# A change to a kernel

A Trainium2 kernel in Tile for eight cores. Each change is traced through the code before it is run; then its result is given, and at the end why.

## The reference

~~~python
import numpy as np
import jax
import jax.numpy as jnp
def _softmax(x, axis=-1):
    return jax.nn.softmax(x, axis=axis)
def _gelu(x):
    return jax.nn.gelu(x, approximate=True)
def _silu(x):
    return jax.nn.silu(x)
def _sigmoid(x):
    return jax.nn.sigmoid(x)
def _layernorm(x, axis=-1, eps=1e-5):
    m = jnp.mean(x, axis=axis, keepdims=True)
    v = jnp.var(x, axis=axis, keepdims=True)
    return (x - m) / jnp.sqrt(v + eps)
def _scatter_add(tgt, idx, src, axis=0):
    return tgt.at[idx].add(src)
def _segment_sum(src, seg, n):
    return jax.ops.segment_sum(src, seg, n)
kernel_name = 'mk_adj_preln_d2_adj_512_a17071'
def setup_float32(seed: int = 0):
    np.random.seed(seed)
    _w = jnp.asarray
    def _rec_inputs():
        import jax
        import jax.numpy as jnp
        _gk = jax.random.key(0)
        x = -0.0002928 + 1 * jax.random.normal(jax.random.fold_in(_gk, 1), (32, 512, 512), jnp.float32)
        _a = jax.random.bernoulli(jax.random.fold_in(_gk, 2), 0.015625, (512, 512))
        _a = jnp.logical_or(_a, jnp.eye(512, dtype=bool))
        _af = _a.astype(jnp.float32)
        adj = _af
        return x, adj
    x, adj = _rec_inputs()
    def _L0_gnn_setup():
        import jax, jax.numpy as jnp
        import numpy as np
        B, N, D = (4, 2048, 512)
        H, HD = (8, 64)
        key = jax.random.key(0)
        ks = jax.random.split(key, 6)
        x = jax.random.normal(ks[0], (B, N, D), dtype=jnp.float32)
        adj = (jax.random.uniform(ks[1], (N, N)) < 0.1).astype(jnp.float32)
        adj = jnp.maximum(adj, jnp.eye(N, dtype=jnp.float32))
        s = 0.02
        Wq = jax.random.normal(ks[2], (D, H * HD), dtype=jnp.float32) * s
        Wk = jax.random.normal(ks[3], (D, H * HD), dtype=jnp.float32) * s
        Wv = jax.random.normal(ks[4], (D, H * HD), dtype=jnp.float32) * s
        bq = jnp.zeros((H * HD,), dtype=jnp.float32)
        bk = jnp.zeros((H * HD,), dtype=jnp.float32)
        bv = jnp.zeros((H * HD,), dtype=jnp.float32)
        return {'x': x, 'adj': adj, 'Wq': Wq, 'bq': bq, 'Wk': Wk, 'bk': bk, 'Wv': Wv, 'bv': bv}
    _L0_gnn_all = _L0_gnn_setup()
    _L0_gnn_in = {k: v for k, v in _L0_gnn_all.items() if k in ('Wq', 'bq', 'Wk', 'bk', 'Wv', 'bv', )}
    del _L0_gnn_all
    def _L1_gnn_setup():
        import jax, jax.numpy as jnp
        import numpy as np
        B, N, F_IN, F_OUT = (16, 2048, 512, 512)
        key = jax.random.key(0)
        k1, k2, k3 = jax.random.split(key, 3)
        x = jax.random.normal(k1, (B, N, F_IN), dtype=jnp.float32)
        adj = jax.random.uniform(k2, (N, N), dtype=jnp.float32)
        bound = np.sqrt(6.0 / F_OUT)
        weight = jax.random.uniform(k3, (F_IN, F_OUT), dtype=jnp.float32, minval=-bound, maxval=bound)
        bias = jnp.zeros((F_OUT,), dtype=jnp.float32)
        return {'x': x, 'adj': adj, 'weight': weight, 'bias': bias}
    _L1_gnn_all = _L1_gnn_setup()
    _L1_gnn_in = {k: v for k, v in _L1_gnn_all.items() if k in ('weight', 'bias', )}
    del _L1_gnn_all
    return {
        "x": x,
        "adj": adj,
        "L0_gnn_Wq": _L0_gnn_in["Wq"],
        "L0_gnn_bq": _L0_gnn_in["bq"],
        "L0_gnn_Wk": _L0_gnn_in["Wk"],
        "L0_gnn_bk": _L0_gnn_in["bk"],
        "L0_gnn_Wv": _L0_gnn_in["Wv"],
        "L0_gnn_bv": _L0_gnn_in["bv"],
        "L1_gnn_weight": _L1_gnn_in["weight"],
        "L1_gnn_bias": _L1_gnn_in["bias"],
    }
def reference_float32(x, adj, L0_gnn_Wq, L0_gnn_bq, L0_gnn_Wk, L0_gnn_bk, L0_gnn_Wv, L0_gnn_bv, L1_gnn_weight, L1_gnn_bias):
    import jax
    import jax.numpy as jnp
    def _L0_gnn_ref(x, adj, Wq, bq, Wk, bk, Wv, bv):
        import jax, jax.numpy as jnp
        import numpy as np
        B, N, D = (4, 2048, 512)
        H, HD = (8, 64)
        b, n, _ = x.shape
        q = (x @ Wq + bq).reshape(b, n, H, HD)
        k = (x @ Wk + bk).reshape(b, n, H, HD)
        v = (x @ Wv + bv).reshape(b, n, H, HD)
        scores = jnp.einsum('bihd,bjhd->bhij', q, k) / jnp.sqrt(jnp.float32(HD))
        mask = jnp.where(adj == 0, jnp.float32(-1000000000.0), jnp.float32(0.0))
        scores = scores + mask[None, None, :, :]
        weights = jax.nn.softmax(scores, axis=-1)
        out = jnp.einsum('bhij,bjhd->bihd', weights, v)
        return out.reshape(b, n, H * HD)
    def _L1_gnn_ref(x, adj, weight, bias):
        import jax, jax.numpy as jnp
        import numpy as np
        B, N, F_IN, F_OUT = (16, 2048, 512, 512)
        deg = adj.sum(axis=1)
        deg_inv_sqrt = jnp.where(deg > 0, jax.lax.rsqrt(deg), 0.0)
        norm_adj = adj * deg_inv_sqrt[:, None] * deg_inv_sqrt[None, :]
        support = jnp.einsum('bni,io->bno', x, weight)
        output = jnp.einsum('nm,bmo->bno', norm_adj, support)
        return output + bias
    h = jnp.maximum(_layernorm(x, axis=-1), 0.0)
    x = x + _L0_gnn_ref(h, adj, L0_gnn_Wq, L0_gnn_bq, L0_gnn_Wk, L0_gnn_bk, L0_gnn_Wv, L0_gnn_bv)
    h = jnp.maximum(_layernorm(x, axis=-1), 0.0)
    x = x + _L1_gnn_ref(h, adj, L1_gnn_weight, L1_gnn_bias)
    return x
_drawn_inputs = setup_float32
def setup_float32(seed=0):
    import zlib
    import numpy as np
    out = dict(_drawn_inputs(seed))
    spreads = {'L0_gnn_bq': (0.0, 0.8),
     'L0_gnn_bk': (0.0, 0.8),
     'L0_gnn_bv': (0.0, 0.1),
     'L1_gnn_bias': (0.0, 0.1)}
    factors = {'L0_gnn_Wq': 8.0, 'L0_gnn_Wk': 8.0}
    for name, (base, spread) in spreads.items():
        noise = np.random.default_rng([zlib.crc32(name.encode()), seed]).standard_normal(out[name].shape)
        drawn = base * np.exp(spread * noise) if base else spread * noise
        out[name] = jnp.asarray(drawn.astype(out[name].dtype))
    for name, factor in factors.items():
        out[name] = (out[name] * factor).astype(out[name].dtype)
    return out
def setup_inputs():
    return {k: jnp.asarray(v).astype(jnp.bfloat16) for k, v in setup_float32(0).items()}
def reference(**inputs):
    out = reference_float32(**{k: v.astype(jnp.float32) for k, v in inputs.items()})
    return jax.tree.map(lambda v: v.astype(jnp.bfloat16), out)
~~~

## The kernel

This version passes the check below.

~~~python
from concourse import mybir
import concourse.bass as bass
from concourse import replica_groups as rg
from concourse.masks import make_identity
ACT = mybir.ActivationFunctionType
ALU = mybir.AluOpType
F32 = mybir.dt.float32
BF16 = mybir.dt.bfloat16
NB = 4
T = 4
D = 512
H = 8
HD = 64
VW = HD + 1
EPS = 1e-5
def input_shard_spec():
    return {"x": (("core_a", "core_b", "hbm"), None, None)}
def kernel(tc, ins, outs):
    nc = tc.nc
    out = outs[0]
    x = ins["x"]
    from contextlib import ExitStack
    with ExitStack() as st:
        const = st.enter_context(tc.tile_pool(name="const", bufs=1))
        work = st.enter_context(tc.tile_pool(name="work", bufs=2))
        small = st.enter_context(tc.tile_pool(name="small", bufs=4))
        psS = st.enter_context(tc.tile_pool(name="psS", bufs=2, space=bass.MemoryType.PSUM))
        psV = st.enter_context(tc.tile_pool(name="psV", bufs=1, space=bass.MemoryType.PSUM))
        psG = st.enter_context(tc.tile_pool(name="psG", bufs=3, space=bass.MemoryType.PSUM))
        xs = [const.tile([128, T, D], BF16, name=f"x{b}") for b in range(NB)]
        xv = [x[b].rearrange("(p i) d -> p i d", p=128) for b in range(NB)]
        wq = const.tile([128, 4, D], BF16, name="wq")
        wk = const.tile([128, 4, D], BF16, name="wk")
        wv = const.tile([128, 4, D], BF16, name="wv")
        wl = const.tile([128, 4, D], BF16, name="wl")
        adj = const.tile([128, T, D], BF16, name="adj")
        bqk = const.tile([128, 2, 4], BF16, name="bqk")
        bv = const.tile([128, D], BF16, name="bv")
        bl = const.tile([128, D], BF16, name="bl")
        wview = lambda k: ins[k].rearrange("(c p) o -> p c o", p=128)
        for i in range(T):
            eng = nc.sync if i % 2 == 0 else nc.scalar
            eng.dma_start(out=xs[0][:, i, :], in_=xv[0][:, i, :])
        with nc.allow_non_contiguous_dma("per-partition biases"):
            nc.scalar.dma_start(out=bqk[:, 0, :], in_=ins["L0_gnn_bq"].rearrange("(c p) -> p c", p=128))
            nc.scalar.dma_start(out=bqk[:, 1, :], in_=ins["L0_gnn_bk"].rearrange("(c p) -> p c", p=128))
        nc.sync.dma_start(out=wq[:], in_=wview("L0_gnn_Wq"))
        nc.sync.dma_start(out=wk[:], in_=wview("L0_gnn_Wk"))
        nc.sync.dma_start(out=adj[:], in_=ins["adj"].rearrange("(p i) m -> p i m", p=128))
        nc.sync.dma_start(out=wv[:], in_=wview("L0_gnn_Wv"))
        nc.sync.dma_start(out=bv[:], in_=ins["L0_gnn_bv"][:].partition_broadcast(128))
        nc.sync.dma_start(out=xs[1][:], in_=xv[1])
        nc.sync.dma_start(out=wl[:], in_=wview("L1_gnn_weight"))
        nc.sync.dma_start(out=bl[:], in_=ins["L1_gnn_bias"][:].partition_broadcast(128))
        nc.sync.dma_start(out=xs[2][:], in_=xv[2])
        nc.sync.dma_start(out=xs[3][:], in_=xv[3])
        ident = const.tile([128, 128], BF16, name="ident")
        make_identity(nc, ident[:])
        mhalf = const.tile([128, 4], F32, name="mhalf")
        nc.gpsimd.memset(mhalf[:], -0.5)
        vaug = [const.tile([128, T, H, VW], BF16, name=f"vaug{k}") for k in range(2)]
        for k in range(2):
            nc.gpsimd.memset(vaug[k][:, :, :, HD:VW], 1.0)
        adjT = const.tile([128, T, D], BF16, name="adjT")
        maskT = const.tile([128, T, D], BF16, name="maskT")
        dis = const.tile([128, T], F32, name="dis")
        rcp_all = const.tile([128, NB, T, H], F32, name="rcp_all")
        def layernorm_stats(src, i, mv, rstd):
            stats = small.tile([128, 6], F32, name="stats", bufs=8)
            nc.vector.bn_stats(stats[:], src[:, i, :])
            nc.vector.bn_aggr(mv[:, i, :], stats[:])
        def rsqrt(mv, rstd, sl):
            ve = small.tile([128, T], F32, name="ve")
            n = sl.stop - sl.start
            nc.vector.tensor_scalar(ve[:, 0:n], mv[:, sl, 1], EPS, None, op0=ALU.add)
            nc.gpsimd.tensor_tensor(rstd[:, sl], ve[:, 0:n], mhalf[:, 0:n], op=ALU.pow)
        hTs, QTs, KTs, x2s = {}, {}, {}, {}
        xns = {}
        def ln1(b):
            mv = small.tile([128, T, 2], F32, name="mv1")
            rstd = small.tile([128, T], F32, name="rstd1")
            xn = work.tile([128, T, D], BF16, name="xn")
            xns[b] = xn
            step = 1 if b == 0 else T
            for i0 in range(0, T, step):
                for i in range(i0, i0 + step):
                    layernorm_stats(xs[b], i, mv, rstd)
                rsqrt(mv, rstd, slice(i0, i0 + step))
                for i in range(i0, i0 + step):
                    nc.vector.tensor_scalar(xn[:, i, :], xs[b][:, i, :], mv[:, i, 0:1], rstd[:, i:i + 1],
                                            op0=ALU.subtract, op1=ALU.mult)
        def transp(b, half):
            if half == 0:
                hTs[b] = work.tile([128, 4, D], BF16, name="hT")
            ps = psG.tile([128, 2, D], BF16, name="psg")
            for c in range(2):
                for i in range(T):
                    dt = 2 * half + c
                    nc.tensor.transpose(ps[:, c, i * 128:(i + 1) * 128], xns[b][:, i, dt * 128:(dt + 1) * 128], ident[:])
            nc.scalar.activation(hTs[b][:, 2 * half:2 * half + 2, :], ps[:], ACT.Relu)
        def proj_qk(b, p, which):
            dst = QTs if which == 0 else KTs
            if p == 0:
                dst[b] = work.tile([128, 4, D], BF16, name="QT" if which == 0 else "KT")
            w = wq if which == 0 else wk
            ps = psG.tile([128, D], F32, name="psg")
            for c in range(4):
                nc.tensor.matmul(ps[:], w[:, c, p * 128:(p + 1) * 128], hTs[b][:, c, :], start=c == 0, stop=c == 3)
            if which == 0:
                nc.scalar.activation(dst[b][:, p, :], ps[:], ACT.Identity, bias=bqk[:, 0, p:p + 1])
            else:
                nc.vector.tensor_scalar(dst[b][:, p, :], ps[:], bqk[:, 1, p:p + 1], None, op0=ALU.add)
        def proj_v(b, j):
            ps = psG.tile([128, D], F32, name="psg")
            for c in range(4):
                nc.tensor.matmul(ps[:], hTs[b][:, c, j * 128:(j + 1) * 128], wv[:, c, :], start=c == 0, stop=c == 3)
            nc.scalar.copy(vaug[b % 2][:, j, :, 0:HD], ps[:].rearrange("p (h d) -> p h d", h=H))
        ws = {}
        def scores(b, p, g):
            if g == 0:
                ws[b, p] = work.tile([128, T, 2, D], BF16, name="w")
            w = ws[b, p]
            tiles = []
            for jj in range(2):
                j = 2 * g + jj
                ps = psS.tile([128, 2, D], F32, name="pss")
                for hh in range(2):
                    r = slice(64 * hh, 64 * hh + 64)
                    nc.tensor.matmul(ps[:, hh, :], KTs[b][r, p, j * 128:(j + 1) * 128], QTs[b][r, p, :], start=True, stop=True)
                tiles.append((j, ps))
            for j, ps in tiles:
                nc.scalar.activation(w[:, j, :, :], ps[:], ACT.Exp, scale=0.125)
                nc.vector.tensor_tensor(w[:, j, :, :], w[:, j, :, :],
                                        maskT[:, j, :].unsqueeze(1).to_broadcast([128, 2, D]), op=ALU.mult)
        def attend(b, p, half):
            if p == 0 and half == 0:
                x2s[b] = work.tile([128, T, D], BF16, name="x2", bufs=3)
            w = ws[b, p]
            ps = psV.tile([128, 2, 2, VW], F32, name="psv")
            for ii in range(2):
                i = 2 * half + ii
                for hh in range(2):
                    for j in range(T):
                        nc.tensor.matmul(ps[:, ii, hh, :], w[:, j, hh, i * 128:(i + 1) * 128],
                                         vaug[b % 2][:, j, 2 * p + hh, :], start=j == 0, stop=j == T - 1)
            rc = rcp_all[:, b, 2 * half:2 * half + 2, 2 * p:2 * p + 2]
            nc.vector.reciprocal(rc, ps[:, :, :, HD])
            o = x2s[b][:, 2 * half:2 * half + 2, p * 128:(p + 1) * 128].rearrange("p i (h d) -> p i h d", h=2)
            nc.vector.tensor_tensor(o, ps[:, :, :, 0:HD], rc.unsqueeze(3).to_broadcast([128, 2, 2, HD]), op=ALU.mult)
        xb1s, h2s, aTs = {}, {}, {}
        def resid1(b):
            xb1 = work.tile([128, T, D], BF16, name="xb1")
            nc.vector.tensor_tensor(xb1[:], xs[b][:], bv[:].unsqueeze(1).to_broadcast([128, T, D]), op=ALU.add)
            xb1s[b] = xb1
        def ln2(b):
            mv = small.tile([128, T, 2], F32, name="mv2")
            rstd = small.tile([128, T], F32, name="rstd2")
            nmr = small.tile([128, T], F32, name="nmr")
            h2 = work.tile([128, T, D], BF16, name="h2")
            h2s[b] = h2
            x2 = x2s[b]
            for i in range(T):
                nc.vector.tensor_tensor(x2[:, i, :], x2[:, i, :], xb1s[b][:, i, :], op=ALU.add)
                layernorm_stats(x2, i, mv, rstd)
            rsqrt(mv, rstd, slice(0, T))
            nc.vector.scalar_tensor_tensor(nmr[:], mv[:, :, 0], -1.0, rstd[:], op0=ALU.mult, op1=ALU.mult)
            for i in range(T):
                nc.scalar.activation(h2[:, i, :], x2[:, i, :], ACT.Relu, bias=nmr[:, i:i + 1], scale=rstd[:, i:i + 1])
            nc.vector.tensor_tensor(x2[:], x2[:], bl[:].unsqueeze(1).to_broadcast([128, T, D]), op=ALU.add)
        def agg(b, c):
            if c == 0:
                aTs[b] = work.tile([128, 4, D], BF16, name="aT")
            ps = psG.tile([128, D], F32, name="psg")
            for m in range(T):
                nc.tensor.matmul(ps[:], h2s[b][:, m, c * 128:(c + 1) * 128], adjT[:, m, :], start=m == 0, stop=m == T - 1)
            nc.scalar.copy(aTs[b][:, c, :], ps[:])
        outs_sb = {}
        def outp(b, i):
            if i == 0:
                outs_sb[b] = work.tile([128, T, D], BF16, name="osb", bufs=2)
            ps = psG.tile([128, D], F32, name="psg")
            for c in range(4):
                nc.tensor.matmul(ps[:], aTs[b][:, c, i * 128:(i + 1) * 128], wl[:, c, :], start=c == 0, stop=c == 3)
            nc.vector.scalar_tensor_tensor(outs_sb[b][:, i, :], ps[:], dis[:, i:i + 1], x2s[b][:, i, :],
                                           op0=ALU.mult, op1=ALU.add)
        ov = out.rearrange("(r b) (p i) d -> b p r i d", r=8, p=128)
        recv_pool = st.enter_context(tc.tile_pool(name="recv", bufs=1))
        dram_pool = st.enter_context(tc.tile_pool(name="recvd", bufs=1, space=bass.MemoryType.DRAM))
        last = recv_pool.tile([128, 7, T, D], BF16, name="last")
        early = [dram_pool.tile([7, 128, T * D], BF16, name=f"early{b}") for b in range(NB - 1)]
        CH = 2
        cc = st.enter_context(tc.collective(replica_groups=[list(range(8))], sems=NB - 1 + CH,
                                            shared_outs=[last[:]] + [e[:] for e in early]))
        def send(b, piece=None):
            osb = outs_sb[b]
            if piece is None:
                sl = slice(0, T)
                sem = cc.sems[b]
            else:
                sl = slice(piece * T // CH, (piece + 1) * T // CH)
                sem = cc.sems[NB - 1 + piece]
            nc.sync.dma_start(out=ov[b][:, 0, sl, :], in_=osb[:, sl, :])
            for arm in tc.SwitchCoreId([mybir.EngineType.Pool, mybir.EngineType.SP], n=128):
                base = arm.logical - arm.logical % 8
                phys = [rg.logical_to_physical_core_id(base + r, arm.node_id_4) for r in range(8)]
                r = arm.logical % 8
                if r:
                    to = rg.CoreAddress.from_physical(phys[0])
                    mask = rg.get_dma_mask_from_physical(phys[r], phys[0])
                    if piece is None:
                        dst = early[b][r - 1]
                        src = osb[:].rearrange("p i d -> p (i d)")
                    else:
                        dst, src = last[:, r - 1, sl, :], osb[:, sl, :]
                    cc.remote_dma(dst, src, remote_sem=sem, pid=to.pnc, routing_id=to.rid, dma_engine_mask=mask)
                else:
                    total = sum(bin(rg.get_dma_mask_from_physical(phys[q], phys[0])).count("1") for q in range(1, 8))
                    got = early[b][:] if piece is None else last[:]
                    if b == 0:
                        cc.wait_entry_barrier(synchronizes=[got])
                    cc.wait_inc(sem, total, acquire=[got])
                    if piece is None:
                        dst = out.rearrange("(r b) (p i) d -> b r p (i d)", r=8, p=128)[b][1:8]
                        nc.sync.dma_start(out=dst, in_=got)
                    else:
                        nc.sync.dma_start(out=ov[b][:, 1:8, sl, :], in_=last[:, :, sl, :])
        def adj_prep():
            deg = small.tile([128, T], F32, name="deg")
            pos = small.tile([128, T], F32, name="pos")
            for half in range(2):
                ps = psG.tile([128, 2, D], BF16, name="psg")
                for c in range(2):
                    j = 2 * half + c
                    cols = adj[:].rearrange("p i (q j) -> p i q j", j=T)
                    for i in range(T):
                        nc.tensor.transpose(ps[:, c, i * 128:(i + 1) * 128], cols[:, i, :, j], ident[:])
                nc.scalar.copy(adjT[:, 2 * half:2 * half + 2, :], ps[:])
            nc.vector.tensor_scalar(maskT[:], adjT[:], 0.0, None, op0=ALU.not_equal)
            nc.vector.tensor_reduce(deg[:], adj[:], axis=mybir.AxisListType.X, op=ALU.add)
            nc.vector.tensor_scalar(pos[:], deg[:], 0.0, None, op0=ALU.is_gt)
            nc.vector.tensor_scalar(deg[:], deg[:], 1e-30, None, op0=ALU.max)
            nc.gpsimd.tensor_tensor(dis[:], deg[:], mhalf[:], op=ALU.pow)
            nc.vector.tensor_tensor(dis[:], dis[:], pos[:], op=ALU.mult)
            for j in range(T):
                nc.vector.tensor_scalar(adjT[:, j, :], adjT[:, j, :], dis[:, j:j + 1], None, op0=ALU.mult)
        def p_pieces(b):
            r = [lambda: (ln1(b), transp(b, 0)), lambda: transp(b, 1)]
            for p in range(4):
                r += [lambda p=p: proj_qk(b, p, 0), lambda p=p: proj_qk(b, p, 1)]
                if p == 0:
                    r += [lambda j=j: proj_v(b, j) for j in range(T)]
            return r
        def l_pieces(b):
            r = [lambda c=c: agg(b, c) for c in range(4)]
            if b < NB - 1:
                return r + [lambda i=i: outp(b, i) for i in range(3)] + [lambda: (outp(b, 3), send(b))]
            n = T // CH
            return r + [lambda i=i: (outp(b, i), send(b, i // n) if i % n == n - 1 else None) for i in range(T)]
        with tc.manual_schedule(engines={mybir.EngineType.PE}):
            ln1(0)
            transp(0, 0)
            transp(0, 1)
            adj_prep()
            first = p_pieces(0)[2:]
            for f in first[:2]:
                f()
            rest0 = first[2:]
            for b in range(NB):
                fill = list(rest0)
                rest0 = []
                late = []
                if b + 1 < NB:
                    fill += p_pieces(b + 1)
                if b > 0:
                    fill += l_pieces(b - 1)
                if b == NB - 1:
                    late, fill = fill[-2:], fill[:-2]
                resid1(b)
                n = len(fill)
                done = 0
                for s in range(8):
                    p, g = s // 2, s % 2
                    need = 4 + 2 * p if b == 0 and p > 0 else 0
                    while done < need:
                        fill[done]()
                        done += 1
                    scores(b, p, g)
                    upto = max(done, n * (s + 1) // 8, 4 if b == 0 else 0)
                    if b == NB - 1:
                        upto = max(0, n * s // 7)
                    while done < upto:
                        fill[done]()
                        done += 1
                    if s >= 2:
                        attend(b, (s - 2) // 2, s % 2)
                for half in range(2):
                    attend(b, 3, half)
                ln2(b)
                for f in late:
                    f()
            for f in l_pieces(NB - 1):
                f()
~~~

## The check

Each version is built for the chip and then run in the instruction-level simulator with its race detector on. The run must end, and the outputs must be finite and agree with the reference within bounds. A version can fail by a data race, a semaphore race, a deadlock, NaN or inf, wrong values, a read of memory that it has not written, or a refusal by the build. The simulator fills memory that was never written with NaN and refuses most reads of bytes that still belong to an earlier tile. Tile gives a tile its slot at its first write; tiles of one tag take their slots in the order in which the code first writes them, while other ready work may be reordered; a deadlock over slots is found when the kernel is built.

## Change 1, to the kernel above

~~~diff
--- before.py
+++ after.py
@@ -41,11 +41,11 @@
         for i in range(T):
             eng = nc.sync if i % 2 == 0 else nc.scalar
             eng.dma_start(out=xs[0][:, i, :], in_=xv[0][:, i, :])
+        nc.sync.dma_start(out=wq[:], in_=wview("L0_gnn_Wq"))
+        nc.scalar.dma_start(out=wk[:], in_=wview("L0_gnn_Wk"))
         with nc.allow_non_contiguous_dma("per-partition biases"):
-            nc.scalar.dma_start(out=bqk[:, 0, :], in_=ins["L0_gnn_bq"].rearrange("(c p) -> p c", p=128))
-            nc.scalar.dma_start(out=bqk[:, 1, :], in_=ins["L0_gnn_bk"].rearrange("(c p) -> p c", p=128))
-        nc.sync.dma_start(out=wq[:], in_=wview("L0_gnn_Wq"))
-        nc.sync.dma_start(out=wk[:], in_=wview("L0_gnn_Wk"))
+            nc.sync.dma_start(out=bqk[:, 0, :], in_=ins["L0_gnn_bq"].rearrange("(c p) -> p c", p=128))
+            nc.sync.dma_start(out=bqk[:, 1, :], in_=ins["L0_gnn_bk"].rearrange("(c p) -> p c", p=128))
         nc.sync.dma_start(out=adj[:], in_=ins["adj"].rearrange("(p i) m -> p i m", p=128))
         nc.sync.dma_start(out=wv[:], in_=wview("L0_gnn_Wv"))
         nc.sync.dma_start(out=bv[:], in_=ins["L0_gnn_bv"][:].partition_broadcast(128))
@@ -65,30 +65,28 @@
         maskT = const.tile([128, T, D], BF16, name="maskT")
         dis = const.tile([128, T], F32, name="dis")
         rcp_all = const.tile([128, NB, T, H], F32, name="rcp_all")
-        def layernorm_stats(src, i, mv, rstd):
-            stats = small.tile([128, 6], F32, name="stats", bufs=8)
-            nc.vector.bn_stats(stats[:], src[:, i, :])
-            nc.vector.bn_aggr(mv[:, i, :], stats[:])
+        def stats(src, i, mv):
+            st6 = small.tile([128, 6], F32, name="st6", bufs=8)
+            nc.vector.bn_stats(st6[:], src[:, i, :])
+            nc.vector.bn_aggr(mv[:, i, :], st6[:])
         def rsqrt(mv, rstd, sl):
             ve = small.tile([128, T], F32, name="ve")
             n = sl.stop - sl.start
             nc.vector.tensor_scalar(ve[:, 0:n], mv[:, sl, 1], EPS, None, op0=ALU.add)
             nc.gpsimd.tensor_tensor(rstd[:, sl], ve[:, 0:n], mhalf[:, 0:n], op=ALU.pow)
         hTs, QTs, KTs, x2s = {}, {}, {}, {}
-        xns = {}
-        def ln1(b):
-            mv = small.tile([128, T, 2], F32, name="mv1")
-            rstd = small.tile([128, T], F32, name="rstd1")
-            xn = work.tile([128, T, D], BF16, name="xn")
-            xns[b] = xn
-            step = 1 if b == 0 else T
-            for i0 in range(0, T, step):
-                for i in range(i0, i0 + step):
-                    layernorm_stats(xs[b], i, mv, rstd)
-                rsqrt(mv, rstd, slice(i0, i0 + step))
-                for i in range(i0, i0 + step):
-                    nc.vector.tensor_scalar(xn[:, i, :], xs[b][:, i, :], mv[:, i, 0:1], rstd[:, i:i + 1],
-                                            op0=ALU.subtract, op1=ALU.mult)
+        xns, ln1s = {}, {}
+        def ln1_stats(b, i):
+            if i == 0:
+                ln1s[b] = (small.tile([128, T, 2], F32, name="mv1"), small.tile([128, T], F32, name="rstd1"))
+                xns[b] = work.tile([128, T, D], BF16, name="xn")
+            stats(xs[b], i, ln1s[b][0])
+        def ln1_rsqrt(b, i0, i1):
+            rsqrt(*ln1s[b], slice(i0, i1))
+        def ln1_apply(b, i):
+            mv, rstd = ln1s[b]
+            nc.vector.tensor_scalar(xns[b][:, i, :], xs[b][:, i, :], mv[:, i, 0:1], rstd[:, i:i + 1],
+                                    op0=ALU.subtract, op1=ALU.mult)
         def transp(b, half):
             if half == 0:
                 hTs[b] = work.tile([128, 4, D], BF16, name="hT")
@@ -106,8 +104,8 @@
             ps = psG.tile([128, D], F32, name="psg")
             for c in range(4):
                 nc.tensor.matmul(ps[:], w[:, c, p * 128:(p + 1) * 128], hTs[b][:, c, :], start=c == 0, stop=c == 3)
-            if which == 0:
-                nc.scalar.activation(dst[b][:, p, :], ps[:], ACT.Identity, bias=bqk[:, 0, p:p + 1])
+            if which == 0 or p % 2 == 0:
+                nc.scalar.activation(dst[b][:, p, :], ps[:], ACT.Identity, bias=bqk[:, which, p:p + 1])
             else:
                 nc.vector.tensor_scalar(dst[b][:, p, :], ps[:], bqk[:, 1, p:p + 1], None, op0=ALU.add)
         def proj_v(b, j):
@@ -152,21 +150,25 @@
             xb1 = work.tile([128, T, D], BF16, name="xb1")
             nc.vector.tensor_tensor(xb1[:], xs[b][:], bv[:].unsqueeze(1).to_broadcast([128, T, D]), op=ALU.add)
             xb1s[b] = xb1
-        def ln2(b):
-            mv = small.tile([128, T, 2], F32, name="mv2")
-            rstd = small.tile([128, T], F32, name="rstd2")
-            nmr = small.tile([128, T], F32, name="nmr")
-            h2 = work.tile([128, T, D], BF16, name="h2")
-            h2s[b] = h2
+        ln2s = {}
+        def ln2_stats(b, i):
+            if i == 0:
+                ln2s[b] = (small.tile([128, T, 2], F32, name="mv2"), small.tile([128, T], F32, name="rstd2"),
+                           small.tile([128, T], F32, name="nmr"))
+                h2s[b] = work.tile([128, T, D], BF16, name="h2")
             x2 = x2s[b]
-            for i in range(T):
-                nc.vector.tensor_tensor(x2[:, i, :], x2[:, i, :], xb1s[b][:, i, :], op=ALU.add)
-                layernorm_stats(x2, i, mv, rstd)
-            rsqrt(mv, rstd, slice(0, T))
-            nc.vector.scalar_tensor_tensor(nmr[:], mv[:, :, 0], -1.0, rstd[:], op0=ALU.mult, op1=ALU.mult)
-            for i in range(T):
-                nc.scalar.activation(h2[:, i, :], x2[:, i, :], ACT.Relu, bias=nmr[:, i:i + 1], scale=rstd[:, i:i + 1])
-            nc.vector.tensor_tensor(x2[:], x2[:], bl[:].unsqueeze(1).to_broadcast([128, T, D]), op=ALU.add)
+            nc.vector.tensor_tensor(x2[:, i, :], x2[:, i, :], xb1s[b][:, i, :], op=ALU.add)
+            stats(x2, i, ln2s[b][0])
+        def ln2_rsqrt(b, i0, i1):
+            rsqrt(ln2s[b][0], ln2s[b][1], slice(i0, i1))
+        def ln2_apply(b, i0, i1):
+            mv, rstd, nmr = ln2s[b]
+            sl = slice(i0, i1)
+            nc.vector.scalar_tensor_tensor(nmr[:, sl], mv[:, sl, 0], -1.0, rstd[:, sl], op0=ALU.mult, op1=ALU.mult)
+            for i in range(i0, i1):
+                nc.scalar.activation(h2s[b][:, i, :], x2s[b][:, i, :], ACT.Relu, bias=nmr[:, i:i + 1], scale=rstd[:, i:i + 1])
+        def ln2_bias(b):
+            nc.vector.tensor_tensor(x2s[b][:], x2s[b][:], bl[:].unsqueeze(1).to_broadcast([128, T, D]), op=ALU.add)
         def agg(b, c):
             if c == 0:
                 aTs[b] = work.tile([128, 4, D], BF16, name="aT")
@@ -174,6 +176,15 @@
             for m in range(T):
                 nc.tensor.matmul(ps[:], h2s[b][:, m, c * 128:(c + 1) * 128], adjT[:, m, :], start=m == 0, stop=m == T - 1)
             nc.scalar.copy(aTs[b][:, c, :], ps[:])
+        def agg_cols(b, i):
+            if i == 0:
+                aTs[b] = work.tile([128, 4, D], BF16, name="aT")
+            ps = psG.tile([128, 4, 128], F32, name="psg")
+            for c in range(4):
+                for m in range(T):
+                    nc.tensor.matmul(ps[:, c, :], h2s[b][:, m, c * 128:(c + 1) * 128], adjT[:, m, i * 128:(i + 1) * 128],
+                                     start=m == 0, stop=m == T - 1)
+            nc.scalar.copy(aTs[b][:, :, i * 128:(i + 1) * 128], ps[:])
         outs_sb = {}
         def outp(b, i):
             if i == 0:
@@ -188,7 +199,7 @@
         dram_pool = st.enter_context(tc.tile_pool(name="recvd", bufs=1, space=bass.MemoryType.DRAM))
         last = recv_pool.tile([128, 7, T, D], BF16, name="last")
         early = [dram_pool.tile([7, 128, T * D], BF16, name=f"early{b}") for b in range(NB - 1)]
-        CH = 2
+        CH = 4
         cc = st.enter_context(tc.collective(replica_groups=[list(range(8))], sems=NB - 1 + CH,
                                             shared_outs=[last[:]] + [e[:] for e in early]))
         def send(b, piece=None):
@@ -224,79 +235,111 @@
                         nc.sync.dma_start(out=dst, in_=got)
                     else:
                         nc.sync.dma_start(out=ov[b][:, 1:8, sl, :], in_=last[:, :, sl, :])
-        def adj_prep():
-            deg = small.tile([128, T], F32, name="deg")
-            pos = small.tile([128, T], F32, name="pos")
-            for half in range(2):
-                ps = psG.tile([128, 2, D], BF16, name="psg")
-                for c in range(2):
-                    j = 2 * half + c
-                    cols = adj[:].rearrange("p i (q j) -> p i q j", j=T)
-                    for i in range(T):
-                        nc.tensor.transpose(ps[:, c, i * 128:(i + 1) * 128], cols[:, i, :, j], ident[:])
-                nc.scalar.copy(adjT[:, 2 * half:2 * half + 2, :], ps[:])
-            nc.vector.tensor_scalar(maskT[:], adjT[:], 0.0, None, op0=ALU.not_equal)
+        deg = small.tile([128, T], F32, name="deg")
+        pos = small.tile([128, T], F32, name="pos")
+        def adj_transp(half):
+            ps = psG.tile([128, 2, D], BF16, name="psg")
+            cols = adj[:].rearrange("p i (q j) -> p i q j", j=T)
+            for c in range(2):
+                j = 2 * half + c
+                for i in range(T):
+                    nc.tensor.transpose(ps[:, c, i * 128:(i + 1) * 128], cols[:, i, :, j], ident[:])
+            sl = slice(2 * half, 2 * half + 2)
+            nc.scalar.copy(adjT[:, sl, :], ps[:])
+            nc.vector.tensor_scalar(maskT[:, sl, :], adjT[:, sl, :], 0.0, None, op0=ALU.not_equal)
+        def degrees():
             nc.vector.tensor_reduce(deg[:], adj[:], axis=mybir.AxisListType.X, op=ALU.add)
             nc.vector.tensor_scalar(pos[:], deg[:], 0.0, None, op0=ALU.is_gt)
             nc.vector.tensor_scalar(deg[:], deg[:], 1e-30, None, op0=ALU.max)
             nc.gpsimd.tensor_tensor(dis[:], deg[:], mhalf[:], op=ALU.pow)
+        def adj_scale():
             nc.vector.tensor_tensor(dis[:], dis[:], pos[:], op=ALU.mult)
             for j in range(T):
                 nc.vector.tensor_scalar(adjT[:, j, :], adjT[:, j, :], dis[:, j:j + 1], None, op0=ALU.mult)
         def p_pieces(b):
-            r = [lambda: (ln1(b), transp(b, 0)), lambda: transp(b, 1)]
-            for p in range(4):
-                r += [lambda p=p: proj_qk(b, p, 0), lambda p=p: proj_qk(b, p, 1)]
-                if p == 0:
-                    r += [lambda j=j: proj_v(b, j) for j in range(T)]
-            return r
+            qk = lambda p: [lambda: proj_qk(b, p, 0), lambda: proj_qk(b, p, 1)]
+            r = [lambda: transp(b, 0), lambda: transp(b, 1)] + qk(0)
+            r += [lambda j=j: proj_v(b, j) for j in range(T)]
+            return r + qk(1) + qk(2) + qk(3)
         def l_pieces(b):
             r = [lambda c=c: agg(b, c) for c in range(4)]
-            if b < NB - 1:
-                return r + [lambda i=i: outp(b, i) for i in range(3)] + [lambda: (outp(b, 3), send(b))]
-            n = T // CH
-            return r + [lambda i=i: (outp(b, i), send(b, i // n) if i % n == n - 1 else None) for i in range(T)]
-        with tc.manual_schedule(engines={mybir.EngineType.PE}):
-            ln1(0)
-            transp(0, 0)
-            transp(0, 1)
-            adj_prep()
-            first = p_pieces(0)[2:]
-            for f in first[:2]:
+            return r + [lambda i=i: outp(b, i) for i in range(3)] + [lambda: (outp(b, 3), send(b))]
+        def v_pieces(b):
+            v = {s: [] for s in range(8)}
+            if b == 0:
+                v[0] += [lambda i=i: ln1_stats(1, i) for i in range(2)]
+                v[1] += [lambda i=i: ln1_stats(1, i) for i in range(2, T)] + [lambda: ln1_rsqrt(1, 0, T)]
+                v[2] += [degrees]
+                v[3] += [lambda i=i: ln1_apply(1, i) for i in range(T)]
+                v[4] += [adj_scale]
+            else:
+                v[0] += [lambda i=i: ln2_stats(b - 1, i) for i in range(T)] + [lambda: ln2_rsqrt(b - 1, 0, T)]
+                v[1] += [lambda: ln2_apply(b - 1, 0, T)]
+                v[2] += [lambda: ln2_bias(b - 1)]
+            if b + 2 < NB:
+                for i in range(T):
+                    v[3 + i] += [lambda i=i: ln1_stats(b + 2, i)]
+                v[6] += [lambda: ln1_rsqrt(b + 2, 0, T)]
+                v[7] += [lambda i=i: ln1_apply(b + 2, i) for i in range(T)]
+            v[5] += [lambda: resid1(b)]
+            return v
+        ET = mybir.EngineType
+        with tc.manual_schedule(engines={ET.PE, ET.DVE, ET.Activation, ET.Pool, ET.SP}):
+            for i in range(3):
+                ln1_stats(0, i)
+                ln1_rsqrt(0, i, i + 1)
+            ln1_apply(0, 0)
+            ln1_stats(0, 3)
+            ln1_rsqrt(0, 3, 4)
+            for i in range(1, T):
+                ln1_apply(0, i)
+            first = p_pieces(0)
+            for f in first[:4]:
                 f()
-            rest0 = first[2:]
+            adj_transp(0)
+            adj_transp(1)
             for b in range(NB):
-                fill = list(rest0)
-                rest0 = []
+                P = p_pieces(b + 1) if b + 1 < NB else []
+                L = l_pieces(b - 1) if b > 0 else []
                 late = []
-                if b + 1 < NB:
-                    fill += p_pieces(b + 1)
-                if b > 0:
-                    fill += l_pieces(b - 1)
-                if b == NB - 1:
-                    late, fill = fill[-2:], fill[:-2]
-                resid1(b)
-                n = len(fill)
-                done = 0
+                if b == 0:
+                    own = first[4:]
+                    plan = [own[0:2], own[2:6], own[6:8], own[8:10], P[0:4], P[4:7], P[7:10], P[10:14]]
+                elif b < NB - 1:
+                    plan = [P[0:3], P[3:6], P[6:8] + L[0:1], L[1:4], L[4:7], L[7:8] + P[8:10], P[10:12], P[12:14]]
+                else:
+                    late = L[6:8]
+                    plan = [[], [], L[0:1], L[1:2], L[2:3], L[3:4], L[4:5], L[5:6]]
+                V = v_pieces(b)
                 for s in range(8):
                     p, g = s // 2, s % 2
-                    need = 4 + 2 * p if b == 0 and p > 0 else 0
-                    while done < need:
-                        fill[done]()
-                        done += 1
                     scores(b, p, g)
-                    upto = max(done, n * (s + 1) // 8, 4 if b == 0 else 0)
-                    if b == NB - 1:
-                        upto = max(0, n * s // 7)
-                    while done < upto:
-                        fill[done]()
-                        done += 1
+                    for f in plan[s][:2]:
+                        f()
                     if s >= 2:
                         attend(b, (s - 2) // 2, s % 2)
-                for half in range(2):
-                    attend(b, 3, half)
-                ln2(b)
-                for f in late:
-                    f()
-            for f in l_pieces(NB - 1):
+                    for f in plan[s][2:]:
+                        f()
+                    for f in V[s]:
+                        f()
+                if b < NB - 1:
+                    for half in range(2):
+                        attend(b, 3, half)
+            for half in range(2):
+                b = NB - 1
+                attend(b, 3, half)
+                for i in range(2 * half, 2 * half + 2):
+                    ln2_stats(b, i)
+                ln2_rsqrt(b, 2 * half, 2 * half + 2)
+            for f in late:
                 f()
+            for half in range(2):
+                ln2_apply(b, 2 * half, 2 * half + 2)
+            ln2_bias(b)
+            agg_cols(b, 0)
+            for i in range(1, T):
+                agg_cols(b, i)
+                outp(b, i - 1)
+                send(b, i - 1)
+            outp(b, T - 1)
+            send(b, T - 1)
~~~

### Trace

1. Hunks in order.
   - Input loads: `wk` moves to the ACT queue and both `bqk` loads move to SP.
   - Layernorm: `stats`, `ln1_stats`, `ln1_rsqrt` and `ln1_apply` replace `ln1`; the stats tag becomes `st6`.
   - `proj_qk`: K pieces with even `p` are evacuated by ACT.
   - `ln2` is split into stats, rsqrt, apply and bias.
   - `agg_cols` is new and uses the `psg` and `aT` tags.
   - `CH` goes from 2 to 4, so `sems` becomes 3+4=7 and send pieces are one `i` wide.
   - `adj_prep` is split into transp, degrees and scale; `deg` and `pos` move out.
   - The schedule now fixes PE, DVE, Activation, Pool and SP, with new `plan` and `v_pieces` lists.

2. Loads. `wq`, `wk` and `bqk` are still written whole, before the schedule begins, and first read in `proj_qk(0,0,*)`. The Trainium skill's DMA page says that issuing engine and queue give no completion order, so only the tracked tile dependency matters. Tile derives it from the access, whichever queue issues the load.

3. First layernorm. Does any `rstd` column get read unwritten? Stats and rsqrt run for 0, 1, 2, then apply 0, then stats and rsqrt for 3, then apply 1 to 3. `rsqrt(*ln1s[b], slice(i0, i1))` receives `mv, rstd, sl`; `ve[:, 0:1]` and `mhalf[:, 0:1]` match. Each column of `rstd` is written by Pool before its apply. `mv1` has four slots for four batches, and `xns[0]` is complete before `transp(0,0)`.

4. Fixed order on five engines. Code order alone cannot make a cycle unless a slot's first write needs a release by a later instruction, so each plan is unrolled. `first` has 14 pieces: two transposes, q0, k0, four v, then q1 to k3. The first four run up front, leaving `own` with ten.
   - b=0: s0 v0,v1; s1 v2,v3,q1,k1; s2 q2,k2; s3 q3,k3. `scores(0,1,0)` at s2 has q1,k1 from s1. `attend(0,0,0)` at s2 has all four v pieces. `scores` for p=2 at s4 and p=3 at s6 are also served.
   - b=0, s4 issues `P[0:4]`, starting with `transp(1,0)`. `ln1_apply(1,i)` is in `v[3]`, after stats in `v[0]`,`v[1]` and rsqrt in `v[1]`. The remaining P pieces fill s5 to s7.

5. Middle batch, b=1. Is batch 2 normalized before its transposes? `v_pieces(0)` puts its stats in `v[3]` to `v[6]`, rsqrt in `v[6]` and apply in `v[7]`, all before b=1. The P slices 0:3, 3:6, 6:8, 8:10, 10:12, 12:14 cover all 14 once. L slices 0:1, 1:4, 4:7, 7:8 cover all eight. `agg(0,0)` at s2 reads `h2s[0]` applied in `v[1]`; `adjT` was scaled in b=0 `v[4]`. `outp(0,0)` at s4 follows `ln2_bias(0)` in `v[2]`. `resid1(0)` in b=0 `v[5]` precedes `ln2_stats(0,*)` in b=1 `v[0]`.

6. Slots.
   - `w`, two slots: `scores(b,2,0)` at s4 needs `ws[b,0]` free; its attends are at s2 and s3. The p=3 tile at s6 takes p=1's slot, attended at s4 and s5. The next batch's p=0 follows attends at s6 and s7; its p=1 at s2 follows the two attends after the loop.
   - `xn[2]` at b=0 `v[7]` follows `transp(0,*)`; `xn[3]` at b=1 `v[7]` follows `transp(1,*)` at b=0 s4.
   - `x2`, three slots: `x2[3]` first written at b=3 s2; `x2[0]` last feeds `outp(0,3)` at b=1 s5.
   - `h2[2]`, `aT[2]` and `osb[2]` are written in b=3, after batch 0's uses and send in b=1. Batch 3's copies follow batch 1's uses in b=2.
   - `vaug[0]` is rewritten for batch 2 in b=1 after every `attend(0,...)`; `vaug[1]` for batch 3 in b=2 likewise.
   - `hT`, `QT`, `KT`: batch 2 begins in b=1 after batch 0's last projections and scores.
   
   Every release precedes the reuse in code order, so no slot cycle appears.

7. PSUM. `psS` holds 2×4 KiB, four banks; `psV` one; `psG` three: eight. The `agg_cols` tile is 4×128×4 = 2048 bytes, one bank. Does `start` on c=1 damage c=0? The Trainium skill's PSUM page says `first_mm` clears bits over the bank, not data. Group c=0 finishes all four m before c=1 starts, and the columns are disjoint, so finished sums stay. `nc.scalar.copy` moves [128,4,128] into `aTs[b][:, :, i*128:(i+1)*128]`, exactly the columns `outp(b,i)` reads.

8. Adjacency. Could the mask see scaled data? `maskT[:, sl, :]` is written from `adjT[:, sl, :]` inside `adj_transp`, before the first scores; `adj_scale` is at `v[4]`. `degrees` writes `deg`, `pos` and, on Pool, `dis`; `adj_scale` multiplies by `pos` afterwards. Values are unchanged.

9. `proj_qk` operands: K on ACT uses Identity with `bqk[:, which, p:p + 1]`, a per-partition bias of the form Q already takes, reading PSUM and writing SBUF. That is legal and computes the same sum.

10. Last batch. L0 to L5 occupy s2 to s7; `late` holds `outp(2,2)` and `outp(2,3)` with `send(2)`, so `osb[2]` is whole at its send. `attend(3,3,0)` completes rows 0,1 of `x2` before `ln2_stats(3,0..1)`; half 1 touches rows 2,3. Both `nmr` halves are written before their activation reads. Bias precedes every `outp(3,i)`. Loop trips: `agg_cols` 1 then `outp` 0 and `send` 0; last, `outp` 3 and `send` 3.

11. Sends. Pieces give `sl` = 0:1, 1:2, 2:3, 3:4 and `cc.sems[3]` to `[6]`, within seven. Each semaphore serves one batch or piece and is waited on once for `total`. Can a later remote piece overwrite what core 0 reads out? Destinations `last[:, r - 1, sl, :]` are disjoint in r and sl. `outp(3,i+1)` writes another row of `osb` than the one in flight.

12. Blocking on core 0. Its `wait_inc` now holds later rsqrt work on the waiting engine until the others send. Could they wait in return? Their arm only issues `remote_dma`, with no printed wait on core 0's result, so the dependency goes one way. The internals of the collective's entry barrier are not printed.

13. Weighing. Space, shapes, first writes and semaphores all close. The riskiest access is the in-order Pool and SP path through `send`, closed by one-way arms and `sem = cc.sems[NB - 1 + piece]`; next is the `agg_cols` bank, closed by consecutive groups. The forecast is a pass, with residual doubt about the fixed order around the core switch.

Verdict before the run: it passes the check (chance of passing: 80 in 100).

### Result

The version passed the check.

## Why change 1 passed

A near version produced NaN or inf:

~~~text
concourse.bass_interp.WorkerFailure: Worker process crashed during simulation: 1 (exit code 1), 2 (exit code 1), 3 (exit code 1), 4 (exit code 1), 5 (exit code 1), 6 (exit code 1), 7 (exit code 1), 8 (exit code 1)
Worker 1 raised bass_rust.NonfiniteError: psg_445 has 131072 nan elements, 100%
(The other workers' errors are in this exception's `raised`, and on stderr.)
~~~

From that version to this one:

~~~diff
--- before.py
+++ after.py
@@ -268,10 +268,9 @@
             v = {s: [] for s in range(8)}
             if b == 0:
+                v[0] += [lambda i=i: ln1_stats(1, i) for i in range(2)]
+                v[1] += [lambda i=i: ln1_stats(1, i) for i in range(2, T)] + [lambda: ln1_rsqrt(1, 0, T)]
                 v[2] += [degrees]
-                v[3] += [adj_scale]
-                for i in range(T):
-                    v[i] += [lambda i=i: ln1_stats(1, i)]
-                v[3] += [lambda: ln1_rsqrt(1, 0, T)]
-                v[4] += [lambda i=i: ln1_apply(1, i) for i in range(T)]
+                v[3] += [lambda i=i: ln1_apply(1, i) for i in range(T)]
+                v[4] += [adj_scale]
             else:
                 v[0] += [lambda i=i: ln2_stats(b - 1, i) for i in range(T)] + [lambda: ln2_rsqrt(b - 1, 0, T)]
~~~

The easiest place to break is batch 1's normalized tile. In batch 0, `plan[4]` is `P[0:4]`, and `for f in plan[s][:2]` issues `transp(1, 0)` and `transp(1, 1)` before `for f in V[s]` at the same trip. `xns[1]` must therefore be filled by `V[3]` at the latest. This version does that with `v[3] += [lambda i=i: ln1_apply(1, i) for i in range(T)]`, after all stats and `ln1_rsqrt(1, 0, T)` by `v[1]`.

The near version put the same call in `v[4]`, after both transposes in code order. `ln1_stats(1, 0)` had already created `xns[1]`, so Python raised nothing, and the read came before any write. The deciding rule comes from the code and the check's statement: a read sees only writes that precede it in code, and unwritten memory is NaN.

The message fits. A `psg` tile with 131072 elements is 128 × 2 × 512, the shape in `transp`; the projection tiles hold 128 × 512 = 65536. `adj_transp` has the same shape, but its input load is untouched. The message names no instruction, but the code leaves only `transp(1, 0)` and `transp(1, 1)`: every other transpose into a tile of that shape reads a tile written earlier in code. Moving `adj_scale` to `v[4]` is harmless: `agg(0, 0)` first reads the scaled `adjT` in batch 1.

On a chip. No chip run of this version is shown, and a pass in the simulator leaves that open.

The trace in hindsight. The forecast was right. Step 4 decided it: it placed `ln1_apply(1,i)` in `v[3]`, ahead of `P[0:4]` at s4, which is exactly what the near version lacked.

Step 12 is false in "Its `wait_inc` now holds later rsqrt work on the waiting engine": by default `cc.wait_inc` executes nothing and holds no engine. Core 0's later accesses to the buffers in `acquire=[got]` wait, here the output DMA on SP. Pool's rsqrt is not held.

Step 13 built its riskiest access, "the in-order Pool and SP path", partly on that; as far as it rested on `wait_inc` holding Pool, it falls away, while the transposes of step 4 were the closer risk. Step 12 also left the entry barrier as unprinted; the pass settles that doubt, and the fixed-order doubt, for the simulator.

To carry over. When normalization is split into pieces and hand-interleaved with transposes in a fixed schedule, check for each batch that the apply writes come earlier in code than the first transpose, including the order of the lists within one trip.
